# A change to a kernel

A Trainium2 kernel in raw Bass. Each change is traced through the code before it is run; then its result is given, and at the end why.

## The reference

~~~python
import numpy as np
import jax
import jax.numpy as jnp
def _softmax(x, axis=-1):
    return jax.nn.softmax(x, axis=axis)
def _gelu(x):
    return jax.nn.gelu(x, approximate=True)
def _silu(x):
    return jax.nn.silu(x)
def _sigmoid(x):
    return jax.nn.sigmoid(x)
def _layernorm(x, axis=-1, eps=1e-05):
    m = jnp.mean(x, axis=axis, keepdims=True)
    v = jnp.var(x, axis=axis, keepdims=True)
    return (x - m) / jnp.sqrt(v + eps)
def _scatter_add(tgt, idx, src, axis=0):
    return tgt.at[idx].add(src)
def _segment_sum(src, seg, n):
    return jax.ops.segment_sum(src, seg, n)
kernel_name = 'mk_cond_resid_d2_seqx_r8_608aa7'
def setup_inputs(seed: int=0):
    np.random.seed(seed)
    _w = jnp.asarray
    def _rec_inputs():
        import jax
        import jax.numpy as jnp
        _rk = jax.random.key(seed)
        x = 7.22e-05 + 1 * jax.random.normal(jax.random.fold_in(_rk, 1), (32, 32, 512), jnp.float32)
        _lenS = 32 - jax.random.randint(jax.random.fold_in(_rk, 7), (32,), 0, max(1, 32 // 4) + 1, jnp.int32)
        _lenS2 = 32 - jax.random.randint(jax.random.fold_in(_rk, 8), (32,), 0, max(1, 32 // 4) + 1, jnp.int32)
        itok_B_2_6 = jax.random.randint(jax.random.fold_in(_rk, 11), (32,), 2, 7, jnp.int32)
        itok_B_8_3872 = jax.random.randint(jax.random.fold_in(_rk, 12), (32,), 8, 3873, jnp.int32)
        return (x, itok_B_2_6, itok_B_8_3872)
    x, itok_B_2_6, itok_B_8_3872 = _rec_inputs()
    def _L0_cond_setup():
        import jax, jax.numpy as jnp
        import numpy as np
        B, N, H, F = (4, 64, 512, 1376)
        L, R, RANK = (1, 16, 16)
        SCALE = 0.5
        key = jax.random.key(seed)
        ks = jax.random.split(key, 12)
        nrm = lambda k, shape, fan: jax.random.normal(k, shape, jnp.float32) * fan ** (-0.5)
        inp = {'x': jax.random.normal(ks[0], (B, N, H), jnp.float32), 'W_gate': nrm(ks[1], (F, H), H), 'W_up': nrm(ks[2], (F, H), H), 'W_down': nrm(ks[3], (H, F), F), 'A_gate': nrm(ks[4], (L, R, RANK, H), H), 'B_gate': nrm(ks[5], (L, R, F, RANK), RANK), 'A_up': nrm(ks[6], (L, R, RANK, H), H), 'B_up': nrm(ks[7], (L, R, F, RANK), RANK), 'A_down': nrm(ks[8], (L, R, RANK, F), F), 'B_down': nrm(ks[9], (L, R, H, RANK), RANK), 'lora_indices': jax.random.randint(ks[10], (B,), 0, R), 'layer_idx': 0}
        return inp
    _L0_cond_all = _L0_cond_setup()
    _L0_cond_in = {k: v for k, v in _L0_cond_all.items() if k in ('W_gate', 'W_up', 'W_down', 'A_gate', 'B_gate', 'A_up', 'B_up', 'A_down', 'B_down')}
    del _L0_cond_all
    def _L1_cond_setup():
        import math
        import jax, jax.numpy as jnp
        import numpy as np
        H, N, B, L = (32, 64, 16, 512)
        DT_MIN, DT_MAX = (0.001, 0.1)
        def _get_kernel(log_dt, C, log_A_real, A_imag, length):
            Cc = C[..., 0] + 1j * C[..., 1]
            dt = jnp.exp(log_dt)
            A = -jnp.exp(log_A_real) + 1j * A_imag
            dtA = A * dt[:, None]
            P = dtA[:, :, None] * jnp.arange(length, dtype=jnp.float32)
            Cs = Cc * (jnp.exp(dtA) - 1.0) / A
            K = 2.0 * jnp.einsum('hn,hnl->hl', Cs, jnp.exp(P)).real
            return K
        key = jax.random.key(seed)
        ks = jax.random.split(key, 6)
        u = jax.random.normal(ks[0], (B, H, L), dtype=jnp.float32)
        length = jax.random.randint(ks[1], (B,), 0, L)
        log_dt = jax.random.uniform(ks[2], (H,), dtype=jnp.float32) * (math.log(DT_MAX) - math.log(DT_MIN)) + math.log(DT_MIN)
        C = jax.random.normal(ks[3], (H, N, 2), dtype=jnp.float32)
        log_A_real = jnp.log(0.5 * jnp.ones((H, N), dtype=jnp.float32))
        A_imag = math.pi * jnp.broadcast_to(jnp.arange(N, dtype=jnp.float32), (H, N))
        D = jax.random.normal(ks[4], (H,), dtype=jnp.float32)
        return {'u': u, 'length': length, 'log_dt': log_dt, 'C': C, 'log_A_real': log_A_real, 'A_imag': A_imag, 'D': D}
    _L1_cond_all = _L1_cond_setup()
    _L1_cond_in = {k: v for k, v in _L1_cond_all.items() if k in ('log_dt', 'C', 'log_A_real', 'A_imag', 'D')}
    del _L1_cond_all
    return {'x': x, 'itok_B_2_6': itok_B_2_6, 'itok_B_8_3872': itok_B_8_3872, 'L0_cond_W_gate': _L0_cond_in['W_gate'], 'L0_cond_W_up': _L0_cond_in['W_up'], 'L0_cond_W_down': _L0_cond_in['W_down'], 'L0_cond_A_gate': _L0_cond_in['A_gate'], 'L0_cond_B_gate': _L0_cond_in['B_gate'], 'L0_cond_A_up': _L0_cond_in['A_up'], 'L0_cond_B_up': _L0_cond_in['B_up'], 'L0_cond_A_down': _L0_cond_in['A_down'], 'L0_cond_B_down': _L0_cond_in['B_down'], 'L1_cond_log_dt': _L1_cond_in['log_dt'], 'L1_cond_C': _L1_cond_in['C'], 'L1_cond_log_A_real': _L1_cond_in['log_A_real'], 'L1_cond_A_imag': _L1_cond_in['A_imag'], 'L1_cond_D': _L1_cond_in['D']}
def reference(x, itok_B_2_6, itok_B_8_3872, L0_cond_W_gate, L0_cond_W_up, L0_cond_W_down, L0_cond_A_gate, L0_cond_B_gate, L0_cond_A_up, L0_cond_B_up, L0_cond_A_down, L0_cond_B_down, L1_cond_log_dt, L1_cond_C, L1_cond_log_A_real, L1_cond_A_imag, L1_cond_D):
    import jax
    import jax.numpy as jnp
    def _L0_cond_ref(x, W_gate, W_up, W_down, A_gate, B_gate, A_up, B_up, A_down, B_down, lora_indices, layer_idx):
        import jax, jax.numpy as jnp
        import numpy as np
        B, N, H, F = (4, 64, 512, 1376)
        L, R, RANK = (1, 16, 16)
        SCALE = 0.5
        def lora_add(base, inp, A, B):
            Ab = A[layer_idx][lora_indices]
            Bb = B[layer_idx][lora_indices]
            t = jnp.einsum('bri,bni->bnr', Ab, inp)
            return base + jnp.einsum('bor,bnr->bno', Bb, t) * SCALE
        gate = lora_add(jnp.einsum('bnh,fh->bnf', x, W_gate), x, A_gate, B_gate)
        up = lora_add(jnp.einsum('bnh,fh->bnf', x, W_up), x, A_up, B_up)
        act = jax.nn.silu(gate) * up
        down = lora_add(jnp.einsum('bnf,hf->bnh', act, W_down), act, A_down, B_down)
        return down
    def _L1_cond_ref(u, length, log_dt, C, log_A_real, A_imag, D):
        import math
        import jax, jax.numpy as jnp
        import numpy as np
        H, N, B, L = (32, 64, 16, 512)
        DT_MIN, DT_MAX = (0.001, 0.1)
        def _get_kernel(log_dt, C, log_A_real, A_imag, length):
            Cc = C[..., 0] + 1j * C[..., 1]
            dt = jnp.exp(log_dt)
            A = -jnp.exp(log_A_real) + 1j * A_imag
            dtA = A * dt[:, None]
            P = dtA[:, :, None] * jnp.arange(length, dtype=jnp.float32)
            Cs = Cc * (jnp.exp(dtA) - 1.0) / A
            K = 2.0 * jnp.einsum('hn,hnl->hl', Cs, jnp.exp(P)).real
            return K
        Bq, Hq, Lq = u.shape
        mask = (jnp.arange(Lq) < length[:, None]).astype(u.dtype)
        u_m = u * mask[:, None, :]
        kernel = _get_kernel(log_dt, C, log_A_real, A_imag, Lq)
        n = 2 * Lq
        k_f = jnp.fft.rfft(kernel, n=n)
        u_f = jnp.fft.rfft(u_m, n=n)
        y = jnp.fft.irfft(u_f * k_f, n=n)[..., :Lq]
        y = y + u_m * D[:, None]
        return y * mask[:, None, :]
    x = x + _L0_cond_ref(x, L0_cond_W_gate, L0_cond_W_up, L0_cond_W_down, L0_cond_A_gate, L0_cond_B_gate, L0_cond_A_up, L0_cond_B_up, L0_cond_A_down, L0_cond_B_down, itok_B_2_6, 0)
    x = x + _L1_cond_ref(x, itok_B_8_3872, L1_cond_log_dt, L1_cond_C, L1_cond_log_A_real, L1_cond_A_imag, L1_cond_D)
    return x
_drawn_inputs = setup_inputs
def setup_inputs(seed=0):
    import zlib
    import numpy as np
    out = dict(_drawn_inputs(seed))
    spreads = {'L1_cond_log_A_real': (-0.6931471824645996, 0.2)}
    factors = {}
    for name, (base, spread) in spreads.items():
        noise = np.random.default_rng([zlib.crc32(name.encode()), seed]).standard_normal(out[name].shape)
        drawn = base * np.exp(spread * noise) if base else spread * noise
        out[name] = jnp.asarray(drawn.astype(out[name].dtype))
    for name, factor in factors.items():
        out[name] = (out[name] * factor).astype(out[name].dtype)
    return out
~~~

## The kernel

This version passes the check below. Parts that the changes do not touch are left out, as marked.

~~~python
import math
from contextlib import ExitStack
import numpy as np
import concourse.bass as bass
from concourse import mybir
from concourse.alu_op_type import AluOpType as ALU
F32 = mybir.dt.float32
F32R = mybir.dt.float32r
I32 = mybir.dt.int32
ACT = mybir.ActivationFunctionType
P = 128
NB, NN, H, F = 32, 32, 512, 1376
WARM = 3
WD_FIRST = 3
RANK, NAD = 16, 16
LORA_SCALE = 0.5
FC = -(-F // P)
KC = H // P
GB = P // RANK
NG = NB // GB
GT = GB * NN
TOK = NB * NN
HT = TOK // 2
NPART = (FC + 1) // 2
MODES = 64
PB = 2
LA, LJ = 16, 32
PAD = P
QN = 4
NQ = 4
HN = QN // 2
SBUF0 = 16512
C_J, C_PHE, C_PHU, C_PHV, C_RANK, C_BLOCK, C_POS = 0, 32, 34, 36, 38, 39, 47
NCONST = C_POS + KC
LOG2E = 1.0 / math.log(2.0)
LN2_HI, LN2_LO = 0.693145751953125, 1.42860676533018518e-06
INV_2PI = 1.0 / (2.0 * math.pi)
PI2_1 = 6.28125
PI2_2 = 2.0 * math.pi - PI2_1
PI_IN = 3.1415925
ROUND = 1.5 * 2.0 ** 23
def constants():
    c = np.zeros((P, NCONST), np.float32)
    p = np.arange(P)
    imag = p // MODES
    c[:, C_J:C_J + LJ] = np.arange(LJ)
    for col, turns in ((C_PHE, (0.25, 0.0)), (C_PHU, (0.25, 0.5)), (C_PHV, (0.0, 0.25))):
        c[:, col] = np.array(turns)[imag]
        c[:, col + 1] = np.array(turns)[imag] * 2.0 * math.pi
    c[:, C_RANK] = p % RANK
    c[:, C_BLOCK:C_BLOCK + GB] = LORA_SCALE * (p[:, None] // RANK == np.arange(GB))
    c[:, C_POS:C_POS + KC] = (P - 1 - p[:, None]) + P * np.arange(KC)
    return c
def program(nc, x_t, x_rev, w_gu, w_d, a_gu, a_d, b_gu, b_d, idx_row, ints, params, skip, consts, out):
    ctx = ExitStack()
    with ctx:
        def sem(name):
            return ctx.enter_context(nc.semaphore(name))
        def at(name, kib, shape, dt=F32):
            return nc.alloc_sbuf_tensor_at(name, shape, dt, offset=SBUF0 + int(kib * 1024))
        ctx.enter_context(nc.sbuf_tensor("slab", [P, (207 * 1024) // 4], F32))
# ... lines 62 to 66 left out
        toep = [at(f"toep{q}", 8 * q, [P, QN, H]) for q in range(NQ)]
# ... lines 68 to 72 left out
        ha_hi = [at("ha_hi0", 72, [P, HT], F32R), at("ha_hi1", 56, [P, HT], F32R)]
        ha_lo = [at("ha_lo0", 76, [P, HT], F32R), at("ha_lo1", 60, [P, HT], F32R)]
        hs = [at(f"hs{s}", 80 + 4 * s, [P, 2, HT]) for s in range(2)]
        hb_hi = [at(f"hb_hi{s}", 64 + 4 * s, [P, HT], F32R) for s in range(2)]
        hb_lo = [at(f"hb_lo{s}", 66 + 4 * s, [P, HT], F32R) for s in range(2)]
        wd_raw = at("wd_raw", 32, [P, FC, H])
        trev = [at(f"trev{s}", 130 + 8 * s, [P, QN, H]) for s in range(2)]
        conv_tmp = [at(f"conv_tmp{s}", 80 + 2 * s, [P, HN, KC * NB]) for s in range(2)]
        t_mask = at("t_mask", 88, [P, 2, TOK])
        silu = [at(f"silu{s}", 88 + 4 * s, [P, TOK]) for s in range(2)]
        td_mask = at("td_mask", 88, [P, TOK])
        k_sb = at("k_sb", 92, [P, NN // 4, LA])
        ssm_e = at("ssm_e", 96, [P, NN, LJ])
        ssm_g = at("ssm_g", 100, [P, NN, LA])
# ... lines 87 to 90 left out
        x1 = at("x1", 102, [P, NN, KC, NB])
# ... lines 92 to 100 left out
        x_res = at("x_res", 178, [P, KC, TOK])
# ... lines 102 to 109 left out
        mask = at("mask", 203.25, [P, KC, NB])
        lens_f = at("lens_f", 203.75, [P, NB])
        zeros = at("zeros", 204, [NN, PAD])
        junk = at("junk", 204.5, [NN, 1])
        block_sb = at("block_sb", 205, [P, GB // PB, NN, PB])
        skip_sb = at("skip_sb", 206, [P, NN // 4, LA])
        ang_g = at("ang_g", 114, [P, 2 * NN * LA])
        turn_g = at("turn_g", 118, [P, 2 * NN * LA])
        warm = at("warm", 56, [P, HT])
        amp_g = at("amp_g", 199, [P, NN * LA])
        banks = ctx.enter_context(nc.psum_tensor("banks", [P, 8, HT], F32))
        k_pad = nc.dram_tensor("k_pad", (NN, PAD + H), F32, kind="Internal").ap()
        d_ints = sem("d_ints")
        d_small = sem("d_small")
# ... lines 124 to 136 left out
        d_t = [sem(f"d_t{q}") for q in range(NQ)]
        d_out = sem("d_out")
# ... lines 139 to 160 left out
        hl_done = sem("hl_done")
# ... lines 162 to 170 left out
        bdh_done = sem("bdh_done")
        bdl_done = sem("bdl_done")
        y_done = sem("y_done")
        x1_done = sem("x1_done")
        bank_free = sem("bank_free")
        conv_done = sem("conv_done")
        rev_done = sem("rev_done")
        out_ready = sem("out_ready")
        k_mm = sem("k_mm")
        k_ready = sem("k_ready")
        dve_chain = sem("dve_chain")
        pool_chain = sem("pool_chain")
        s_rates = sem("s_rates")
# ... lines 184 to 191 left out
        def by_k(w, k0, k1):
            return w[:].rearrange("p (g k) f -> p g k f", k=KC)[:, :, k0:k1, :]
        def spread(ap, dims):
            return bass.AP(tensor=ap.tensor, offset=ap.offset, ap=[list(ap.ap[0])] + dims)
        names = ("are dt x_ k_ r_ p_ s_ ai cr ci ar th r1 ra ea tnh sh sn em cm zre zim den rden "
# ... lines 197 to 202 left out
        def small(name, width=1):
            return sm[:, slot[name]:slot[name] + width, :].rearrange("p a b -> p (a b)")
        def c_col(i):
            return cst[:, i:i + 1]
        @block.sync
        def _(sp):
            def load_toeplitz(q, turn_):
                first = k_pad[0:1, 0:1]
                src = bass.AP(tensor=first.tensor, offset=(turn_ * NQ + q) * QN * (PAD + H) + PAD - (P - 1),
                              ap=[[1, P], [PAD + H, QN], [1, H]])
                sp.dma_start(toep[q][:], src).then_inc(d_t[q], 16)
            sp.dma_start(by_k(w_raw[0], 0, 1), by_k(w_gu[0], 0, 1)).then_inc(d_first, 16)
            sp.dma_start(x_raw[:, 0, 0:HT], x_t[:, 0, 0:HT]).then_inc(d_x_first, 16)
            sp.dma_start(x_raw[:, 0, HT:TOK], x_t[:, 0, HT:TOK]).then_inc(d_x[0], 16)
            sp.dma_start(idx_sb[:], idx_row).then_inc(d_idx, 16)
            sp.dma_start(by_k(w_raw[0], 1, KC), by_k(w_gu[0], 1, KC)).then_inc(d_w[0], 16)
            for k in range(1, KC):
                sp.dma_start(x_raw[:, k, :], x_t[:, k, :]).then_inc(d_x[k], 16)
            sp.wait_ge(d_idx, 16)
            def gather_a(batches):
                _, ads = nc.values_load_multi_w_load_instructions(
                    idx_sb[0:1, batches], engines=[mybir.EngineType.SP], min_val=0, max_val=NAD - 1,
                    skip_runtime_bounds_check_because="an adaptor's index")
                for b, ad in zip(range(batches.start, batches.stop), ads):
                    sp.dma_start(agu_raw[:, b:b + 1, :, :].rearrange("p b r c -> p b (r c)"),
                                 a_gu[bass.ds(ad, 1), :, :].rearrange("o p c -> p o c")).then_inc(d_agu[b // GB], 16)
            gather_a(slice(0, GB))
            sp.dma_start(ints_sb[:], ints).then_inc(d_ints, 16)
            sp.dma_start(cst[:], consts).then_inc(d_ints, 16)
            sp.dma_start(w_raw[1][:], w_gu[1]).then_inc(d_w[1], 16)
            gather_a(slice(2 * GB, 3 * GB))
            sp.dma_start(sm[:, 0:5, :].rearrange("p a b -> p (a b)"), params).then_inc(d_small, 16)
            sp.dma_start(skip_sb[:], skip).then_inc(d_small, 16)
            gather_a(slice(NB - GB // 2, NB))
            def load_w(j, s):
                sp.wait_ge(wh_done, j - 1)
                sp.wait_ge(wl_done, j - 1)
                sp.dma_start(w_raw[s][:], w_gu[bass.ds(j, 1)].rearrange("o p c f -> p (o c) f")).then_inc(d_w[s], 16)
            with sp.Fori(0, 3) as i:
                load_w(2 * i + 2, 0)
# ... lines 243 to 246 left out
            with sp.Fori(0, NG) as g:
# ... lines 248 to 250 left out
                for i, ad in enumerate(ads):
                    sp.dma_start(ad_raw[:, bass.ds(g * GB + i, 1), :],
                                 a_d[bass.ds(ad, 1), :, :].rearrange("o p c -> p o c")).then_inc(d_ad, 16)
            load_w(9, 1)
            load_w(10, 0)
            sp.wait_ge(bh_done, FC)
            sp.wait_ge(bl_done, FC)
            sp.wait_ge(gu_done, FC - 1)
            sp.dma_start(wd_raw[:, 0:WD_FIRST, :], w_d[:, 0:WD_FIRST, :]).then_inc(d_wd[0], 16)
            sp.dma_start(wd_raw[:, WD_FIRST:FC, :], w_d[:, WD_FIRST:FC, :]).then_inc(d_wd[1], 16)
            sp.wait_ge(gu_done, FC)
            sp.dma_start(x_res[:], x_rev).then_inc(d_xres, 16)
            sp.wait_ge(zeros_ready, 1)
            sp.dma_start(k_pad[:, 0:PAD], zeros[:]).then_inc(d_kpad, 16)
# ... lines 265 to 267 left out
                             k_sb[t * LJ:(t + 1) * LJ]).then_inc(d_kpad, 16)
            sp.wait_ge(d_kpad, 16 * 5)
            sp.wait_ge(down_used, FC)
            for q in range(NQ):
                load_toeplitz(q, 0)
            for q in range(NQ):
                sp.wait_ge(rev_done, q + 1)
                load_toeplitz(q, 1)
            cuts = list(range(0, NN, QN)) + [NN - HN, NN]
            for n0, n1 in zip(cuts, cuts[1:]):
                sp.wait_ge(out_ready, n1 // HN)
                sp.dma_start(out[:, n0:n1, :],
                             x1[:, n0:n1, :, :].rearrange("p n c b -> p n (c b)")).then_inc(d_out, 16)
            sp.wait_ge(d_out, 16 * (len(cuts) - 1))
        @block.gpsimd
        def _(pool):
            chain = [0]
            def link(ins):
                chain[0] += 1
                ins.then_inc(pool_chain, 1)
                pool.wait_ge(pool_chain, chain[0])
            def gather_part(part):
                for g in range(NG):
                    nc.gpsimd.indirect_dma_start(
                        out=b_raw[:, part, g, :], out_offset=None, in_=b_gu,
                        in_offset=bass.IndirectOffsetOnAxis(ap=rows[:, part, g:g + 1], axis=0)).then_inc(d_b, 16)
            def split_w(j, s):
                pool.wait_ge(wh_done, j + 1)
                if not (isinstance(j, int) and j < 2):
                    pool.wait_ge(w_used, j - 1)
                nc.gpsimd.tensor_tensor(w_lo[s][:], w_raw[s][:], w_hi[s][:].bitcast(F32),
                                        ALU.subtract).then_inc(wl_done, 1)
# ... lines 300 to 353 left out
            def split_wd(u, j, s):
                pool.wait_ge(wdh_done, u + 1)
                if u < 2:
                    pool.wait_ge(s_e, 2)
                else:
                    pool.wait_ge(down_used, u - 1)
                nc.gpsimd.tensor_tensor(wd_lo[s][:], wd_raw[:, bass.ds(j, 1), :].rearrange("p o c -> p (o c)"), wd_hi[s][:].bitcast(F32),
                                        ALU.subtract).then_inc(wdl_done, 1)
# ... lines 362 to 377 left out
        def _(act):
            act.wait_ge(zeros_ready, 1)
            nc.scalar.activation(junk[:], zeros[:, 0:1], ACT.Exp)
            def split_w(j, s):
                if isinstance(j, int):
                    act.wait_ge(d_w[s], 16 * (j // 2 + 1))
                if not (isinstance(j, int) and j < 2):
                    act.wait_ge(w_used, j - 1)
                nc.scalar.copy(w_hi[s][:], w_raw[s][:]).then_inc(wh_done, 1)
            def split_b(pair, s):
                act.wait_ge(d_b, 64 * (pair + 1))
                if not (isinstance(pair, int) and pair == 0):
                    act.wait_ge(gu_done, 2 * pair + s - 1)
                nc.scalar.copy(b_hi[s][:], b_raw[:, bass.ds(pair, 1), :, s * 2 * P:(s + 1) * 2 * P].rearrange(
                    "p o g c -> p (o g) c")).then_inc(bh_done, 1)
            def make_silu(j, s):
                act.wait_ge(gu_done, j + 1)
                if not (isinstance(j, int) and j < 2):
                    act.wait_ge(hid_done, j - 1)
                nc.scalar.activation(silu[s][:], banks[:, 4 * s:4 * s + 2, :].rearrange("p h t -> p (h t)"),
                                     ACT.Silu).then_inc(silu_done, 1)
            def split_x(k):
                act.wait_ge(d_x[k], 16)
                nc.scalar.copy(x_hi[:, k, :], x_raw[:, k, :]).then_inc(xh_done, 1)
# ... lines 402 to 456 left out
            def split_wd(u, j, s):
                if isinstance(u, int) and u in (0, WD_FIRST):
                    act.wait_ge(d_wd[u // WD_FIRST], 16)
                if isinstance(u, int) and u < 2:
                    act.wait_ge(s_e, 2)
                else:
                    act.wait_ge(down_used, u - 1)
                nc.scalar.copy(wd_hi[s][:], wd_raw[:, bass.ds(j, 1), :].rearrange("p o c -> p (o c)")).then_inc(wdh_done, 1)
            def copy_ad(j, s):
                if isinstance(j, int) and j < 2:
                    act.wait_ge(d_ad, 16 * NB)
                    act.wait_ge(bl_done, 8)
                    act.wait_ge(bh_done, 8)
                else:
                    act.wait_ge(down_used, j - 1)
                nc.scalar.copy(ad_rows[s][:].rearrange("p (b r) -> p b r", r=RANK),
                               ad_raw[:, :, bass.ds(j * RANK, RANK)]).then_inc(ad_done, 1)
            def split_ha(j, s):
                if isinstance(j, int) and j == 0:
                    act.wait_ge(w_used, 10)
                elif isinstance(j, int) and j == 1:
                    act.wait_ge(gu_done, FC)
                else:
                    act.wait_ge(down_used, j - 1)
                act.wait_ge(hid_done, j + 1)
                nc.scalar.copy(ha_hi[s][:], hid[:, 0, bass.ds(j * HT, HT)]).then_inc(hh_done, 1)
            def split_a(j, s):
                copy_ad(j, s)
                split_ha(j, s)
                split_wd(j, j, s)
# ... lines 487 to 495 left out
            for g in range(NG):
                nc.scalar.copy(bd_hi[:, g, :], bd_raw[:, g, :]).then_inc(bdh_done, 1)
                split_a(5 + g, (5 + g) % 2)
            split_a(9, 1)
            split_a(10, 0)
            def split_b_unit(j, s):
                if isinstance(j, int) and j < 2:
                    act.wait_ge(w_used, FC)
                else:
                    act.wait_ge(down_used, j + 10)
                nc.scalar.copy(hb_hi[s][:], hid[:, 1, bass.ds(j * HT, HT)]).then_inc(hh_done, 1)
            split_b_unit(0, 0)
            split_wd(FC, 0, 1)
            act.wait_ge(tdm_done, 1)
            nc.scalar.copy(td_hi[:], td_mask[:]).then_inc(tdh_done, 1)
            split_b_unit(1, 1)
            split_wd(FC + 1, 1, 0)
            with act.Fori(0, 4) as i:
                split_b_unit(2 * i + 2, 0)
                split_wd(2 * i + FC + 2, 2 * i + 2, 1)
                split_b_unit(2 * i + 3, 1)
                split_wd(2 * i + FC + 3, 2 * i + 3, 0)
            split_b_unit(10, 0)
            split_wd(2 * FC - 1, FC - 1, 1)
            act.wait_ge(hl_done, 2 * FC)
            for t in range(2 * NQ):
                act.wait_ge(d_t[t % NQ], 16 * (t // NQ + 1))
                if t >= 2:
                    act.wait_ge(conv_done, 2 * (t - 1))
                nc.scalar.copy(trev[t % 2][:].rearrange("p n (d q) -> p (n d) q", q=P),
                               toep[t % NQ][:].rearrange("p n (d q) -> p (n d) q", q=P)[:, :, ::-1],
                               ).then_inc(rev_done, 1)
        @block.vector
        def _(dve):
            v = nc.vector
            chain = [0]
            def link(ins):
                chain[0] += 1
                ins.then_inc(dve_chain, 1)
                dve.wait_ge(dve_chain, chain[0])
            def split_x(k):
                dve.wait_ge(xh_done, k + 1)
                v.tensor_tensor(x_lo[:, k, :], x_raw[:, k, :], x_hi[:, k, :].bitcast(F32),
                                ALU.subtract).then_inc(xl_done, 1)
            v.memset(zeros[:], 0.0).then_inc(zeros_ready, 1)
            v.memset(warm[:], 0.0).then_inc(warm_ready, 1)
            def low(dst, raw, hi):
                return v.tensor_tensor(dst, raw, hi.bitcast(F32), ALU.subtract)
            dve.wait_ge(first_hi, 1)
            low(by_k(w_lo[0], 0, 1), by_k(w_raw[0], 0, 1), by_k(w_hi[0], 0, 1)).then_inc(first_lo, 1)
            dve.wait_ge(first_hi, 2)
            low(x_lo[:, 0, 0:HT], x_raw[:, 0, 0:HT], x_hi[:, 0, 0:HT]).then_inc(first_lo, 1)
            dve.wait_ge(xh_done, 1)
            low(x_lo[:, 0, HT:TOK], x_raw[:, 0, HT:TOK], x_hi[:, 0, HT:TOK]).then_inc(xl_done, 1)
            dve.wait_ge(wh_done, 1)
            low(by_k(w_lo[0], 1, KC), by_k(w_raw[0], 1, KC), by_k(w_hi[0], 1, KC)).then_inc(wl_done, 1)
# ... lines 552 to 563 left out
            def keep_own(dst, src, groups):
                return v.tensor_tensor(
                    dst.rearrange("p (g q c) -> p g q c", g=groups, q=GB // PB),
                    spread(src, [[PB * NN, groups], [0, GB // PB], [1, PB * NN]]),
                    spread(block_sb[:], [[0, groups], [PB * NN, GB // PB], [1, PB * NN]]), ALU.mult)
            def mask_t(i):
                half, gu = i // 2, i % 2
                hb = slice(half * HT, (half + 1) * HT)
                dve.wait_ge(la_done, 2 * (half + 1))
                keep_own(t_mask[:, gu, hb], banks[:, 4 + half, gu * PB * NN * 2:(gu + 1) * PB * NN * 2],
                         2).then_inc(tm_done, 1)
                dve.wait_ge(th_done, i + 1)
                v.tensor_tensor(t_lo[:, gu, hb], t_mask[:, gu, hb], t_hi[:, gu, hb].bitcast(F32),
                                ALU.subtract).then_inc(tl_done, 1)
# ... lines 578 to 581 left out
            def split_b(pair, s_):
                dve.wait_ge(bh_done, 2 * pair + s_ + 1)
                if not (isinstance(pair, int) and pair == 0):
                    dve.wait_ge(gu_done, 2 * pair + s_ - 1)
                v.tensor_tensor(b_lo[s_][:], b_raw[:, bass.ds(pair, 1), :, s_ * 2 * P:(s_ + 1) * 2 * P].rearrange(
                    "p o g c -> p (o g) c"), b_hi[s_][:].bitcast(F32), ALU.subtract).then_inc(bl_done, 1)
            split_b(0, 0)
            split_b(0, 1)
            def make_hid(j, s_):
                dve.wait_ge(silu_done, j + 1)
                v.tensor_tensor(hid[:, :, bass.ds(j * HT, HT)], silu[s_][:].rearrange("p (h t) -> p h t", h=2),
                                banks[:, 4 * s_ + 2:4 * s_ + 4, :], ALU.mult).then_inc(hid_done, 1)
            make_hid(0, 0)
            make_hid(1, 1)
            split_b(1, 0)
            split_b(1, 1)
            link(v.tensor_copy(lens_f[:], ints_sb[:, 0:NB]))
            link(v.tensor_tensor(mask[:], spread(lens_f[:], [[0, KC], [1, NB]]),
                                 spread(cst[:, C_POS:C_POS + KC], [[1, KC], [0, NB]]), ALU.is_gt))
            dve.wait_ge(d_small, 32)
            xx, kk, rr, pp, ee = (small(n, 2) for n in ("ldt", "k0", "r0", "p0", "e0"))
            link(v.tensor_scalar(kk, xx, LOG2E, ROUND, ALU.mult, ALU.add))
            link(v.tensor_scalar(kk, kk, ROUND, -126.0, ALU.subtract, ALU.max))
            link(v.tensor_scalar(kk, kk, 127.0, None, ALU.min))
            link(v.scalar_tensor_tensor(rr, kk, -LN2_HI, xx, ALU.mult, ALU.add))
            link(v.scalar_tensor_tensor(rr, kk, -LN2_LO, rr, ALU.mult, ALU.add))
# ... lines 608 to 612 left out
            def reduce_turns(r, x, k, turns=None):
                if turns is None:
                    link(v.tensor_scalar(k, x, INV_2PI, ROUND, ALU.mult, ALU.add))
                    link(v.tensor_scalar(k, k, ROUND, None, ALU.subtract))
                else:
                    link(v.tensor_scalar(k, x, INV_2PI, turns, ALU.mult, ALU.add))
                    link(v.tensor_scalar(k, k, ROUND, ROUND, ALU.add, ALU.subtract))
                link(v.scalar_tensor_tensor(r, k, -PI2_1, x, ALU.mult, ALU.add))
                link(v.scalar_tensor_tensor(r, k, -PI2_2, r, ALU.mult, ALU.add))
# ... lines 622 to 630 left out
            def phase(seg, col):
                link(v.tensor_scalar(seg, seg, c_col(col), PI_IN, ALU.add, ALU.min))
# ... lines 633 to 684 left out
            def copy_h(j, s_):
                if isinstance(j, int) and j < 2:
                    dve.wait_ge(wl_done, FC)
                else:
                    dve.wait_ge(down_used, j - 1)
                v.tensor_copy(hs[s_][:], hid[:, :, bass.ds(j * HT, HT)]).then_inc(hs_done, 1)
            def split_ha(j, s_):
                dve.wait_ge(hh_done, j + 1)
                v.tensor_tensor(ha_lo[s_][:], hid[:, 0, bass.ds(j * HT, HT)], ha_hi[s_][:].bitcast(F32),
                                ALU.subtract).then_inc(hl_done, 1)
            def split_a(j, s_):
                copy_h(j, s_)
                split_ha(j, s_)
            split_a(0, 0)
            for half in range(2):
                dve.wait_ge(silu_done, FC + half)
                v.tensor_tensor(hid[:, half, (FC - 1) * HT:FC * HT], silu[0][:, half * HT:(half + 1) * HT],
                                banks[:, 2 + half, :], ALU.mult).then_inc(hid_done, 1)
            dve.wait_ge(k_mm, 1)
            v.tensor_tensor(k_sb[:], banks[:, 6, 0:NN // 4 * LA].rearrange("p (h a) -> p h a", a=LA), skip_sb[:],
                            ALU.add).then_inc(k_ready, 1)
            with dve.Fori(0, 5) as i:
                split_a(2 * i + 1, 1)
                split_a(2 * i + 2, 0)
            dve.wait_ge(wdl_done, FC)
            def split_hb(j, s_):
                dve.wait_ge(hh_done, FC + j + 1)
                v.tensor_tensor(hb_lo[s_][:], hid[:, 1, bass.ds(j * HT, HT)], hb_hi[s_][:].bitcast(F32),
                                ALU.subtract).then_inc(hl_done, 1)
                dve.wait_ge(wdh_done, FC + j + 1)
                v.tensor_tensor(wd_lo[1 - s_][:], wd_raw[:, bass.ds(j, 1), :].rearrange("p o c -> p (o c)"),
                                wd_hi[1 - s_][:].bitcast(F32), ALU.subtract).then_inc(wdl_done, 1)
            def residual(half, c, bank, n0=0, n1=NN):
                dve.wait_ge(y_done, half * KC + c + 1)
                ins = v.tensor_tensor(
                    x1[:, n0:n1, c, half * 2 * GB:(half + 1) * 2 * GB].rearrange("p n (q b) -> p q n b", b=PB),
                    banks[:, bank, :].rearrange("p (q n b) -> p q n b", n=NN, b=PB)[:, :, n0:n1, :],
                    x_res[:, c, half * HT:(half + 1) * HT].rearrange("p (q n b) -> p q n b", n=NN, b=PB)[
                        :, :, n0:n1, :], ALU.add)
                ins.then_inc(x1_done if half else bank_free, 1)
            split_hb(0, 0)
            dve.wait_ge(td_done, 1)
            keep_own(td_mask[:], banks[:, 4, 0:NG * PB * NN], NG).then_inc(tdm_done, 1)
            dve.wait_ge(tdh_done, 1)
            v.tensor_tensor(td_lo[:], td_mask[:], td_hi[:].bitcast(F32), ALU.subtract).then_inc(tdl_done, 1)
# ... lines 730 to 732 left out
                split_hb(2 + c, c % 2)
                residual(0, c, c)
            split_hb(6, 0)
            with dve.Fori(0, 2) as i:
                split_hb(2 * i + 7, 1)
                split_hb(2 * i + 8, 0)
            for c in range(KC - 1):
                residual(1, c, 4 + c)
            residual(1, KC - 1, 4 + KC - 1, 0, QN)
            residual(1, KC - 1, 4 + KC - 1, QN, NN)
            with dve.Fori(0, 2) as it:
                for u in range(2 * NQ):
                    dve.wait_ge(conv_done, 2 * NQ * it + u + 1)
                    n0 = bass.ds(2 * NQ * HN * it + HN * u, HN)
                    tmp = conv_tmp[u % 2]
                    v.tensor_tensor(tmp[:], banks[:, u % NQ, 0:HN * P].rearrange("p (n c) -> p n c", n=HN),
                                    spread(mask[:], [[0, HN], [1, KC * NB]]), ALU.mult).then_inc(bank_free, 1)
                    dve.wait_ge(bank_free, KC + 2 * NQ * it + u + 1)
                    x1n = x1[:, n0, :, :].rearrange("p n c b -> p n (c b)")
                    v.tensor_tensor(x1n, x1n, tmp[:], ALU.add).then_inc(out_ready, 1)
        @block.tensor
        def _(pe):
            mm = nc.tensor.matmul
            def three(dst, st_hi, st_lo, mv_hi, mv_lo, start, stop):
                mm(dst, st_hi, mv_hi, start=start, stop=False)
                mm(dst, st_hi, mv_lo, start=False, stop=False)
                return mm(dst, st_lo, mv_hi, start=False, stop=stop)
            def dense(s, half, gu):
                for k in range(KC):
                    c = gu * KC + k
                    hb = slice(half * HT, (half + 1) * HT)
                    last = three(banks[:, 4 * s + 2 * gu + half, :], w_hi[s][:, c, :], w_lo[s][:, c, :],
                                 x_hi[:, k, hb], x_lo[:, k, hb], k == 0, False)
                return last
            def lora(s):
                for half in range(2):
                    for gu in range(2):
                        for gg in range(2):
                            g = 2 * half + gg
                            last = three(banks[:, 4 * s + 2 * gu + half, gg * GT:(gg + 1) * GT],
                                         b_hi[s][:, g, gu * P:(gu + 1) * P], b_lo[s][:, g, gu * P:(gu + 1) * P],
                                         t_hi[:, gu, g * GT:(g + 1) * GT], t_lo[:, gu, g * GT:(g + 1) * GT],
                                         False, gg == 1)
                last.then_inc(gu_done, 1)
# ... lines 777 to 826 left out
            def chunk(j, s):
                pe.wait_ge(wh_done, j + 1)
                pe.wait_ge(wl_done, j + 1)
                pe.wait_ge(hid_done, j - 1)
                for half in range(2):
                    for gu in range(2):
                        last = dense(s, half, gu)
                last.then_inc(w_used, 1)
                pe.wait_ge(bh_done, j + 1)
                pe.wait_ge(bl_done, j + 1)
                lora(s)
# ... lines 838 to 848 left out
            def down(s, half_bank, order, mv_hi, mv_lo, s_w, start, waits=()):
                for n, c in enumerate(order):
                    if n < len(waits) and waits[n] is not None:
                        pe.wait_ge(*waits[n])
                    last = three(banks[:, half_bank + c, :], wd_hi[s_w][:, c * P:(c + 1) * P],
                                 wd_lo[s_w][:, c * P:(c + 1) * P], mv_hi, mv_lo, start, False)
                last.then_inc(down_used, 1)
# ... lines 856 to 879 left out
            def unit_b(j, s, first=False):
                pe.wait_ge(hh_done, FC + j + 1)
                pe.wait_ge(hl_done, FC + j + 1)
                pe.wait_ge(wdh_done, FC + j + 1)
                pe.wait_ge(wdl_done, FC + j + 1)
                waits = ((k_ready, 1), None, (tdm_done, 1)) if first else ()
                down(s, 4, (2, 3, 0, 1), hb_hi[s][:], hb_lo[s][:], 1 - s, first, waits)
            def lora_down(half):
                for c in range(KC):
                    for gg in range(2):
                        g = 2 * half + gg
                        if half == 0 and c == 0:
                            pe.wait_ge(bdh_done, NG)
                            pe.wait_ge(bdl_done, NG)
                        last = three(banks[:, 4 * half + c, gg * GT:(gg + 1) * GT], bd_hi[:, g, c * P:(c + 1) * P],
                                     bd_lo[:, g, c * P:(c + 1) * P], td_hi[:, g * GT:(g + 1) * GT],
                                     td_lo[:, g * GT:(g + 1) * GT], False, gg == 1)
                    last.then_inc(y_done, 1)
            unit_b(0, 0, first=True)
            pe.wait_ge(tdh_done, 1)
            pe.wait_ge(tdl_done, 1)
            lora_down(0)
            with pe.Fori(0, 5) as i:
                unit_b(2 * i + 1, 1)
                unit_b(2 * i + 2, 0)
            lora_down(1)
            pe.wait_ge(x1_done, KC)
            for u in range(NN // HN):
                pe.wait_ge(rev_done, u // 2 + 1)
                pe.wait_ge(bank_free, u + 1)
                if u == 2:
                    pe.wait_ge(x1_done, KC + 1)
                for n in range(HN):
                    src = x1[:, HN * u + n, :, :].rearrange("p c b -> p (c b)")
                    for d in range(KC):
                        last = mm(banks[:, u % NQ, n * P + d * NB:(n + 1) * P],
                                  trev[u // 2 % 2][:, HN * (u % 2) + n, d * P:(d + 1) * P],
                                  src[:, 0:(KC - d) * NB], start=(d == 0), stop=(d == KC - 1))
                last.then_inc(conv_done, 1)
def kernel(x, itok_B_2_6, itok_B_8_3872, L0_cond_W_gate, L0_cond_W_up, L0_cond_W_down, L0_cond_A_gate,
           L0_cond_B_gate, L0_cond_A_up, L0_cond_B_up, L0_cond_A_down, L0_cond_B_down, L1_cond_log_dt,
           L1_cond_C, L1_cond_log_A_real, L1_cond_A_imag, L1_cond_D):
    import concourse.bacc as bacc
    from concourse.bass_utils import run_bass_kernel_spmd
    def pad_f(a, axis, size=FC * P):
        width = [(0, 0)] * a.ndim
        width[axis] = (0, size - a.shape[axis])
        return np.pad(a, width)
    x = np.asarray(x)
    x_t = x.reshape(NB // PB, PB, NN, KC, P).transpose(4, 3, 0, 2, 1).reshape(P, KC, TOK)
    w = np.stack([pad_f(np.asarray(a), 0) for a in (L0_cond_W_gate, L0_cond_W_up)])
    w_gu = w.reshape(2, FC, P, KC, P).transpose(1, 4, 0, 3, 2).reshape(FC, P, 2 * KC, P)
    w_d = pad_f(np.asarray(L0_cond_W_down), 1).T.reshape(FC, P, KC, P)[..., ::-1].transpose(1, 0, 2, 3)
    w_d = w_d.reshape(P, FC, H)
    a = np.stack([np.asarray(L0_cond_A_gate)[0], np.asarray(L0_cond_A_up)[0]])
    a_gu = a.reshape(2, NAD, RANK, KC, P).transpose(1, 4, 2, 0, 3).reshape(NAD, P, RANK * 2 * KC)
    a_d = pad_f(np.asarray(L0_cond_A_down)[0], 2).reshape(NAD, RANK, FC, P).transpose(0, 3, 2, 1)
    a_d = a_d.reshape(NAD, P, FC * RANK)
    b = np.stack([pad_f(np.asarray(m)[0], 1, 2 * NPART * P) for m in (L0_cond_B_gate, L0_cond_B_up)])
    b_gu = b.reshape(2, NAD, NPART, 2, P, RANK).transpose(2, 1, 5, 3, 0, 4).reshape(NPART * NAD * RANK, 4 * P)
    b_d = np.asarray(L0_cond_B_down)[0].transpose(0, 2, 1).reshape(NAD * RANK, KC, P)[..., ::-1]
    b_d = b_d.reshape(NAD * RANK, H)
    idx = np.asarray(itok_B_2_6)
    ints = np.concatenate([np.tile(np.asarray(itok_B_8_3872), (P, 1)),
                           np.repeat(idx.reshape(NG, GB).T, RANK, axis=0)], axis=1)
    c = np.asarray(L1_cond_C)
    rates = np.stack([np.tile(np.asarray(L1_cond_log_dt), (MODES, 1)), np.asarray(L1_cond_log_A_real).T,
                      np.asarray(L1_cond_A_imag).T, c[:, :, 0].T, c[:, :, 1].T], axis=1)
    params = np.concatenate([rates, rates], axis=0).reshape(P, 5 * NN)
    skip = np.zeros((4, LJ, NN // 4, LA), np.float32)
    skip[:, 0, :, 0] = np.asarray(L1_cond_D).reshape(4, NN // 4)
    skip = skip.reshape(P, NN // 4, LA)
    nc = bacc.Bacc("TRN2", target_bir_lowering=False, num_devices=1)
    arrays, args = {}, []
    for name, v in (("x_t", x_t), ("x_rev", x_t[::-1]), ("w_gu", w_gu), ("w_d", w_d), ("a_gu", a_gu), ("a_d", a_d), ("b_gu", b_gu),
                    ("b_d", b_d), ("idx_row", idx.reshape(1, NB)), ("ints", ints), ("params", params),
                    ("skip", skip), ("consts", constants())):
        v = np.ascontiguousarray(v)
        arrays[name] = v
        args.append(nc.dram_tensor(name, v.shape, mybir.dt.from_np(v.dtype), kind="ExternalInput").ap())
    out = nc.dram_tensor("out", (P, NN, KC * NB), F32, kind="ExternalOutput").ap()
    program(nc, *args, out)
    r = run_bass_kernel_spmd(nc, [arrays], core_ids=[0])
    y = r.results[0]["out"][::-1]
    return y.reshape(P, NN, KC, NB).transpose(3, 1, 2, 0).reshape(NB, NN, H)
~~~

## The check

Each version is built for the chip and then run in the instruction-level simulator with its race detector on. The run must end, and the outputs must be finite and agree with the reference within bounds. A version can fail by a data race, a semaphore race, a deadlock, NaN or inf, wrong values, a read of memory that it has not written, or a refusal by the build. The simulator fills memory that was never written with NaN and refuses most reads of bytes that still belong to an earlier tile.

## Change 1, to the kernel above

~~~diff
--- before.py
+++ after.py
@@ -28,7 +28,7 @@
 PAD = P
 QN = 4
 NQ = 4
-HN = QN // 2
+STEPS = NN // QN
 SBUF0 = 16512
 C_J, C_PHE, C_PHU, C_PHV, C_RANK, C_BLOCK, C_POS = 0, 32, 34, 36, 38, 39, 47
 NCONST = C_POS + KC
@@ -51,7 +51,7 @@
     c[:, C_BLOCK:C_BLOCK + GB] = LORA_SCALE * (p[:, None] // RANK == np.arange(GB))
     c[:, C_POS:C_POS + KC] = (P - 1 - p[:, None]) + P * np.arange(KC)
     return c
-def program(nc, x_t, x_rev, w_gu, w_d, a_gu, a_d, b_gu, b_d, idx_row, ints, params, skip, consts, out):
+def program(nc, x_t, x_rev, w_gu, w_d, a_gu, a_d, b_gu, b_d, idx_row, ints, params, skip, eye, consts, out):
     ctx = ExitStack()
     with ctx:
         def sem(name):
@@ -76,8 +76,8 @@
         hb_hi = [at(f"hb_hi{s}", 64 + 4 * s, [P, HT], F32R) for s in range(2)]
         hb_lo = [at(f"hb_lo{s}", 66 + 4 * s, [P, HT], F32R) for s in range(2)]
         wd_raw = at("wd_raw", 32, [P, FC, H])
-        trev = [at(f"trev{s}", 130 + 8 * s, [P, QN, H]) for s in range(2)]
-        conv_tmp = [at(f"conv_tmp{s}", 80 + 2 * s, [P, HN, KC * NB]) for s in range(2)]
+        conv_tmp = [at(f"conv_tmp{s}", 80 + 2 * s, [P, QN, KC, NB]) for s in range(2)]
+        conv_sb = [at(f"conv_sb{s}", 84 + 2 * s, [P, H]) for s in range(2)]
         t_mask = at("t_mask", 88, [P, 2, TOK])
         silu = [at(f"silu{s}", 88 + 4 * s, [P, TOK]) for s in range(2)]
         td_mask = at("td_mask", 88, [P, TOK])
@@ -113,6 +113,7 @@
         junk = at("junk", 204.5, [NN, 1])
         block_sb = at("block_sb", 205, [P, GB // PB, NN, PB])
         skip_sb = at("skip_sb", 206, [P, NN // 4, LA])
+        eye_sb = at("eye_sb", 206.5, [P, P])
         ang_g = at("ang_g", 114, [P, 2 * NN * LA])
         turn_g = at("turn_g", 118, [P, 2 * NN * LA])
         warm = at("warm", 56, [P, HT])
@@ -174,7 +175,8 @@
         x1_done = sem("x1_done")
         bank_free = sem("bank_free")
         conv_done = sem("conv_done")
-        rev_done = sem("rev_done")
+        sum_copied = sem("sum_copied")
+        back_done = sem("back_done")
         out_ready = sem("out_ready")
         k_mm = sem("k_mm")
         k_ready = sem("k_ready")
@@ -233,6 +235,7 @@
             gather_a(slice(2 * GB, 3 * GB))
             sp.dma_start(sm[:, 0:5, :].rearrange("p a b -> p (a b)"), params).then_inc(d_small, 16)
             sp.dma_start(skip_sb[:], skip).then_inc(d_small, 16)
+            sp.dma_start(eye_sb[:], eye).then_inc(d_small, 16)
             gather_a(slice(NB - GB // 2, NB))
             def load_w(j, s):
                 sp.wait_ge(wh_done, j - 1)
@@ -271,14 +274,16 @@
             for q in range(NQ):
                 load_toeplitz(q, 0)
             for q in range(NQ):
-                sp.wait_ge(rev_done, q + 1)
+                sp.wait_ge(conv_done, q + 1)
                 load_toeplitz(q, 1)
-            cuts = list(range(0, NN, QN)) + [NN - HN, NN]
-            for n0, n1 in zip(cuts, cuts[1:]):
-                sp.wait_ge(out_ready, n1 // HN)
-                sp.dma_start(out[:, n0:n1, :],
-                             x1[:, n0:n1, :, :].rearrange("p n c b -> p n (c b)")).then_inc(d_out, 16)
-            sp.wait_ge(d_out, 16 * (len(cuts) - 1))
+            for t in range(STEPS - 1):
+                sp.wait_ge(out_ready, t + 1)
+                sp.dma_start(out[:, t * QN:(t + 1) * QN, :, :], x1[:, t * QN:(t + 1) * QN, :, :]).then_inc(d_out, 16)
+            for half in range(2):
+                cs = slice(half * KC // 2, (half + 1) * KC // 2)
+                sp.wait_ge(out_ready, STEPS + half)
+                sp.dma_start(out[:, NN - QN:NN, cs, :], x1[:, NN - QN:NN, cs, :]).then_inc(d_out, 16)
+            sp.wait_ge(d_out, 16 * (STEPS + 1))
         @block.gpsimd
         def _(pool):
             chain = [0]
@@ -517,14 +522,18 @@
                 split_wd(2 * i + FC + 3, 2 * i + 3, 0)
             split_b_unit(10, 0)
             split_wd(2 * FC - 1, FC - 1, 1)
-            act.wait_ge(hl_done, 2 * FC)
-            for t in range(2 * NQ):
-                act.wait_ge(d_t[t % NQ], 16 * (t // NQ + 1))
+            def copy_sums(t, l0, l1):
+                nc.scalar.copy(conv_sb[t % 2][:, l0:l1].rearrange("p (c l) -> p c l", l=P),
+                               banks[:, t % 2, l0:l1].rearrange("p (c l) -> p c l", l=P)[:, :, ::-1],
+                               ).then_inc(sum_copied, 1)
+            for t in range(STEPS):
+                act.wait_ge(conv_done, t + 1)
                 if t >= 2:
-                    act.wait_ge(conv_done, 2 * (t - 1))
-                nc.scalar.copy(trev[t % 2][:].rearrange("p n (d q) -> p (n d) q", q=P),
-                               toep[t % NQ][:].rearrange("p n (d q) -> p (n d) q", q=P)[:, :, ::-1],
-                               ).then_inc(rev_done, 1)
+                    act.wait_ge(back_done, t - 1)
+                if t < STEPS - 1:
+                    copy_sums(t, 0, H)
+            for half in range(2):
+                copy_sums(STEPS - 1, half * H // 2, (half + 1) * H // 2)
         @block.vector
         def _(dve):
             v = nc.vector
@@ -598,7 +607,7 @@
             link(v.tensor_copy(lens_f[:], ints_sb[:, 0:NB]))
             link(v.tensor_tensor(mask[:], spread(lens_f[:], [[0, KC], [1, NB]]),
                                  spread(cst[:, C_POS:C_POS + KC], [[1, KC], [0, NB]]), ALU.is_gt))
-            dve.wait_ge(d_small, 32)
+            dve.wait_ge(d_small, 48)
             xx, kk, rr, pp, ee = (small(n, 2) for n in ("ldt", "k0", "r0", "p0", "e0"))
             link(v.tensor_scalar(kk, xx, LOG2E, ROUND, ALU.mult, ALU.add))
             link(v.tensor_scalar(kk, kk, ROUND, -126.0, ALU.subtract, ALU.max))
@@ -714,13 +723,13 @@
                 dve.wait_ge(wdh_done, FC + j + 1)
                 v.tensor_tensor(wd_lo[1 - s_][:], wd_raw[:, bass.ds(j, 1), :].rearrange("p o c -> p (o c)"),
                                 wd_hi[1 - s_][:].bitcast(F32), ALU.subtract).then_inc(wdl_done, 1)
-            def residual(half, c, bank, n0=0, n1=NN):
+            def residual(half, c, bank):
                 dve.wait_ge(y_done, half * KC + c + 1)
                 ins = v.tensor_tensor(
-                    x1[:, n0:n1, c, half * 2 * GB:(half + 1) * 2 * GB].rearrange("p n (q b) -> p q n b", b=PB),
-                    banks[:, bank, :].rearrange("p (q n b) -> p q n b", n=NN, b=PB)[:, :, n0:n1, :],
-                    x_res[:, c, half * HT:(half + 1) * HT].rearrange("p (q n b) -> p q n b", n=NN, b=PB)[
-                        :, :, n0:n1, :], ALU.add)
+                    x1[:, :, c, half * 2 * GB:(half + 1) * 2 * GB].rearrange("p n (q b) -> p q n b", b=PB),
+                    banks[:, bank, :].rearrange("p (q n b) -> p q n b", n=NN, b=PB),
+                    x_res[:, c, half * HT:(half + 1) * HT].rearrange("p (q n b) -> p q n b", n=NN, b=PB),
+                    ALU.add)
                 ins.then_inc(x1_done if half else bank_free, 1)
             split_hb(0, 0)
             dve.wait_ge(td_done, 1)
@@ -736,20 +745,21 @@
             with dve.Fori(0, 2) as i:
                 split_hb(2 * i + 7, 1)
                 split_hb(2 * i + 8, 0)
-            for c in range(KC - 1):
+            for c in range(KC):
                 residual(1, c, 4 + c)
-            residual(1, KC - 1, 4 + KC - 1, 0, QN)
-            residual(1, KC - 1, 4 + KC - 1, QN, NN)
-            with dve.Fori(0, 2) as it:
-                for u in range(2 * NQ):
-                    dve.wait_ge(conv_done, 2 * NQ * it + u + 1)
-                    n0 = bass.ds(2 * NQ * HN * it + HN * u, HN)
-                    tmp = conv_tmp[u % 2]
-                    v.tensor_tensor(tmp[:], banks[:, u % NQ, 0:HN * P].rearrange("p (n c) -> p n c", n=HN),
-                                    spread(mask[:], [[0, HN], [1, KC * NB]]), ALU.mult).then_inc(bank_free, 1)
-                    dve.wait_ge(bank_free, KC + 2 * NQ * it + u + 1)
-                    x1n = x1[:, n0, :, :].rearrange("p n c b -> p n (c b)")
-                    v.tensor_tensor(x1n, x1n, tmp[:], ALU.add).then_inc(out_ready, 1)
+            def add_masked(t, i, c0, c1, bank):
+                dve.wait_ge(back_done, i + 1)
+                tmp = conv_tmp[t % 2][:, :, c0:c1, :]
+                v.tensor_tensor(
+                    tmp, banks[:, bank, :].rearrange("p (c n b) -> p n c b", c=KC, n=QN)[:, :, c0:c1, :],
+                    spread(mask[:, c0:c1, :], [[0, QN], [NB, c1 - c0], [1, NB]]), ALU.mult).then_inc(bank_free, 1)
+                dve.wait_ge(bank_free, KC + i + 1)
+                x1n = x1[:, t * QN:(t + 1) * QN, c0:c1, :]
+                v.tensor_tensor(x1n, x1n, tmp, ALU.add).then_inc(out_ready, 1)
+            for t in range(STEPS - 1):
+                add_masked(t, t, 0, KC, 2 + t % 2)
+            for half in range(2):
+                add_masked(STEPS - 1, STEPS - 1 + half, half * KC // 2, (half + 1) * KC // 2, 3 + half)
         @block.tensor
         def _(pe):
             mm = nc.tensor.matmul
@@ -903,19 +913,33 @@
                 unit_b(2 * i + 1, 1)
                 unit_b(2 * i + 2, 0)
             lora_down(1)
-            pe.wait_ge(x1_done, KC)
-            for u in range(NN // HN):
-                pe.wait_ge(rev_done, u // 2 + 1)
-                pe.wait_ge(bank_free, u + 1)
-                if u == 2:
-                    pe.wait_ge(x1_done, KC + 1)
-                for n in range(HN):
-                    src = x1[:, HN * u + n, :, :].rearrange("p c b -> p (c b)")
-                    for d in range(KC):
-                        last = mm(banks[:, u % NQ, n * P + d * NB:(n + 1) * P],
-                                  trev[u // 2 % 2][:, HN * (u % 2) + n, d * P:(d + 1) * P],
-                                  src[:, 0:(KC - d) * NB], start=(d == 0), stop=(d == KC - 1))
+            def conv(t):
+                q, turn_ = t % NQ, t // NQ
+                pe.wait_ge(d_t[q], 16 * (turn_ + 1))
+                if t >= 2:
+                    pe.wait_ge(sum_copied, t - 1)
+                for c in range(KC):
+                    if t == 0:
+                        pe.wait_ge(x1_done, c + 1)
+                    for n in range(QN):
+                        last = mm(banks[n * NB:(n + 1) * NB, t % 2, c * P:H], x1[:, t * QN + n, c, :],
+                                  toep[q][:, n, 0:H - c * P], start=(c == 0), stop=(c == KC - 1))
                 last.then_inc(conv_done, 1)
+            def bring_back(t, i, c0, c1, bank):
+                pe.wait_ge(sum_copied, i + 1)
+                if t >= 2:
+                    pe.wait_ge(bank_free, KC + t - 1)
+                for c in range(c0, c1):
+                    last = nc.tensor.transpose(banks[:, bank, c * P:(c + 1) * P],
+                                               conv_sb[t % 2][:, c * P:(c + 1) * P], eye_sb[:])
+                last.then_inc(back_done, 1)
+            pe.wait_ge(d_small, 48)
+            conv(0)
+            for t in range(1, STEPS):
+                conv(t)
+                bring_back(t - 1, t - 1, 0, KC, 2 + (t - 1) % 2)
+            for half in range(2):
+                bring_back(STEPS - 1, STEPS - 1 + half, half * KC // 2, (half + 1) * KC // 2, 3 + half)
 def kernel(x, itok_B_2_6, itok_B_8_3872, L0_cond_W_gate, L0_cond_W_up, L0_cond_W_down, L0_cond_A_gate,
            L0_cond_B_gate, L0_cond_A_up, L0_cond_B_up, L0_cond_A_down, L0_cond_B_down, L1_cond_log_dt,
            L1_cond_C, L1_cond_log_A_real, L1_cond_A_imag, L1_cond_D):
@@ -953,12 +977,12 @@
     arrays, args = {}, []
     for name, v in (("x_t", x_t), ("x_rev", x_t[::-1]), ("w_gu", w_gu), ("w_d", w_d), ("a_gu", a_gu), ("a_d", a_d), ("b_gu", b_gu),
                     ("b_d", b_d), ("idx_row", idx.reshape(1, NB)), ("ints", ints), ("params", params),
-                    ("skip", skip), ("consts", constants())):
+                    ("skip", skip), ("eye", np.eye(P, dtype=np.float32)), ("consts", constants())):
         v = np.ascontiguousarray(v)
         arrays[name] = v
         args.append(nc.dram_tensor(name, v.shape, mybir.dt.from_np(v.dtype), kind="ExternalInput").ap())
-    out = nc.dram_tensor("out", (P, NN, KC * NB), F32, kind="ExternalOutput").ap()
+    out = nc.dram_tensor("out", (P, NN, KC, NB), F32, kind="ExternalOutput").ap()
     program(nc, *args, out)
     r = run_bass_kernel_spmd(nc, [arrays], core_ids=[0])
     y = r.results[0]["out"][::-1]
-    return y.reshape(P, NN, KC, NB).transpose(3, 1, 2, 0).reshape(NB, NN, H)
+    return y.transpose(3, 1, 2, 0).reshape(NB, NN, H)
~~~

### Trace

**Step 1: hunks in order.**
- `HN` goes; `STEPS = NN // QN` = 8.
- `program` gains `eye`.
- `trev` (130–146 KiB) goes; `conv_tmp` becomes `[P, QN, KC, NB]`; `conv_sb` arrives at 84 and 86 KiB.
- `eye_sb` at 206.5 KiB.
- `rev_done` is replaced by `sum_copied` and `back_done`.
- SP loads `eye` (`d_small`), reloads `toep` on `conv_done`, and stores nine pieces of `out`.
- ACT: reversal of `toep` goes; `copy_sums` from banks 0/1 arrives.
- DVE: `d_small` wait 32 → 48; `residual` is no longer split; `add_masked` reads banks 2, 3, 4.
- PE: `conv` into banks 0/1, `bring_back` into banks 2, 3, 4.
- Host: `eye` input, 4-D `out`.

**Step 2: space.** `skip_sb` is 8·16·4 = 512 B, so it ends at 206.5. `eye_sb` is 128·4 = 512 B and ends at 207, exactly the slab's end. In bytes, 16512 + 207·1024 = 228480, below the 229376 active bytes of a partition. `conv_tmp` is 4·4·32·4 = 2048 B: 80–82 and 82–84. `conv_sb` is 512·4 = 2048 B: 84–86 and 86–88. Nothing spills into 88.

**Step 3: old contents of 80–88.** `hs0` and `hs1` lie there, written by DVE in `copy_h`; their consumer is in lines left out (partly left out: unit_a). ACT first writes `conv_sb` after `act.wait_ge(conv_done, t + 1)`, and DVE first writes `conv_tmp` after `back_done`. Both increments come from PE instructions behind all `unit_b` work. The Trainium skill's TensorE page says matmuls end in program order, so earlier PE reads are over.

**Step 4: eye.** Three DMAs now add to `d_small`: 48. The printed DVE wait is 48 and PE has `pe.wait_ge(d_small, 48)` before the first transpose. Neither accepts a partial total. Any other wait on it would be in unprinted lines.

**Step 5: the arithmetic of conv.** `toep[q][p, n, j]` holds k[p + j − 127]. Partition p of `x1` holds position 127 − p of chunk c. The product summed over p is Σ x[l]·k[j − l], with j counted from the chunk's start, and it goes to `c * P:H`. For c = 0 it covers 512 columns; c = 3 uses 128 columns of `toep` and writes 384:512. Shapes agree: stationary [128, 32], moving [128, 512 − 128c], output [32, 512 − 128c]. The former input was unmasked too; causality and the final mask make that harmless.

**Step 6: does one `start` damage another n's sum?** Order is c outer, n inner, so four groups are open in one bank. Each n writes partitions 32n to 32n + 31, one whole quadrant. The Trainium skill's PSUM page gives the zero region as the bank times the written quadrants and says groups in different quadrants of one bank are independent. At c = 0 each group sets all 512 columns; c = 1, 2, 3 accumulate there. Starts 0/32/64/96 are valid column tiles, and all use the same full row span, so the row-tile collision does not arise.

**Step 7: layout after conv.** Partition is (n, b), column l in natural order. `copy_sums` reverses each 128-column block with `[:, :, ::-1]`, staying inside the block. The transpose of block c gives partition 127 − l and columns (n, b) at `c * P`. `"p (c n b) -> p n c b"` matches. The mask spread has steps 0, `NB`, 1 from offset `c0 * NB`; `C_POS` is 127 − p + 128c, the same reversal. Host `y.transpose(3, 1, 2, 0)` yields b, n, c, p after the flip. Values agree.

**Step 8: first writes of banks 0–3.** conv(0) writes bank 0 after `x1_done` ≥ 1, with no `bank_free` wait. Has `residual(0, 0)` finished reading bank 0, and are the half-0 columns of `x1` written? All `residual(0, c)` precede `residual(1, 0)` on DVE. The skill's DVE queue is strict FIFO, but issue alone is not completion; its VectorE page adds that after each op the next normally starts only once the pipe empties, with an exception for instructions not held. More directly, the old first unit read all half-0 columns after `x1_done` ≥ 4 and `bank_free` ≥ 1, so residual(0,1..3) were ordered for it only through a later DVE increment. That version passed the race check, so this form of order is accepted. The same edge covers banks 1, 2, 3. Bank 4's last reader, `residual(1, 0)`, is counted directly.

**Step 9: PE and ACT counts.** Trips t = 0, 1: conv into banks 0 and 1. conv(2) into bank 0 waits `sum_copied` ≥ 1, which is copy 0. conv(5) into bank 1 waits 4: copies 0–3. conv(7) waits 6: copies through 5, the last reader of bank 1. ACT at t = 2 rewrites `conv_sb[0]` after `back_done` ≥ 1; at t = 7 after 6, so transposes of t = 5 are done. The two last copies raise `sum_copied` to 8 and 9, which `bring_back` asks for with i = 7 and 8. Each half is 256 columns, chunks 0–1 then 2–3. Indices close.

**Step 10: banks 2–4.** `bring_back(2)` into bank 2 waits `bank_free` ≥ 5: four residuals plus add 0. `bring_back(6)` waits 9, so add 4 has read bank 2. The last pair waits 10: add 5 has read bank 3. Half 0 goes to bank 3, half 1 to bank 4, so DVE reading half 0 meets no PE write in its bank. ACT reads only banks 0/1, and conv(t + 1) uses the other of those two. No collision.

**Step 11: DVE and SP.** The masked product is linked by `bank_free` ≥ KC + i + 1 before `tmp` is read. Writing `x1` for t follows `back_done` t + 1, hence conv(t). The final two use i = 7 and 8. `out_ready` ends at 9; SP waits 1..7, 8, 9, and `d_out` 144 = 16·9. `toep[q]` is reloaded after `conv_done` q + 1, its only reader of that turn; conv(4) then wants 32 on `d_t[0]`.

**Step 12: is there a cycle?** conv(1) needs no copy; `bring_back(0)` needs copy 0, which needs conv(0). Conv(4) needs SP's reload, which needs only conv(0). SP reaches its stores after the reloads, and no compute waits for a store. No cycle.

**Step 13: operands.** The multiply takes one PSUM input with three free dims; the output is fp32 SBUF. ACT reads fp32 PSUM with a negative step. Transpose input, identity and output are all fp32, 128 by 128. DMA touches only SBUF and DRAM. Nothing here breaks a stated rule.

**Step 14: forecast.** No fault was found. The riskiest new access is conv(0)'s write of bank 0 without a `bank_free` wait, closed by `pe.wait_ge(x1_done, c + 1)` behind the DVE's ordered residuals. The quadrant-wise accumulation is next, closed by 32-row outputs. The version should pass.

Verdict before the run: it passes the check (chance of passing: 85 in 100).

### Result

The version passed the check.

## Why change 1 passed

A near version gave wrong values:

~~~text
output 0 (32, 32, 512): relative error 1.209e+00 (under 2e-2 is asked for); farthest at (15, 25, 196): 1.8820502758026123 for 25.392744064331055
~~~

From that version to this one (the hunks that bear on the fault; 6 others are left out):

~~~diff
--- before.py
+++ after.py
@@ -523,13 +523,16 @@
             split_b_unit(10, 0)
             split_wd(2 * FC - 1, FC - 1, 1)
+            def copy_sums(t, l0, l1):
+                nc.scalar.copy(conv_sb[t % 2][:, l0:l1].rearrange("p (c l) -> p c l", l=P),
+                               banks[:, t % 2, l0:l1].rearrange("p (c l) -> p c l", l=P)[:, :, ::-1],
+                               ).then_inc(sum_copied, 1)
             for t in range(STEPS):
                 act.wait_ge(conv_done, t + 1)
                 if t >= 2:
-                    act.wait_ge(flip_done, t - 1)
+                    act.wait_ge(back_done, t - 1)
                 if t < STEPS - 1:
-                    nc.scalar.copy(conv_sb[t % 2][:], banks[:, t % 2, :]).then_inc(sum_copied, 1)
+                    copy_sums(t, 0, H)
             for half in range(2):
-                ls = slice(half * H // 2, (half + 1) * H // 2)
-                nc.scalar.copy(conv_sb[(STEPS - 1) % 2][:, ls], banks[:, (STEPS - 1) % 2, ls]).then_inc(sum_copied, 1)
+                copy_sums(STEPS - 1, half * H // 2, (half + 1) * H // 2)
         @block.vector
         def _(dve):
@@ -929,13 +932,13 @@
                 for c in range(c0, c1):
                     last = nc.tensor.transpose(banks[:, bank, c * P:(c + 1) * P],
-                                               conv_sb[t % 2][:, c * P:(c + 1) * P], flip_sb[:])
-                last.then_inc(flip_done, 1)
+                                               conv_sb[t % 2][:, c * P:(c + 1) * P], eye_sb[:])
+                last.then_inc(back_done, 1)
             pe.wait_ge(d_small, 48)
             conv(0)
             for t in range(1, STEPS):
                 conv(t)
-                flip_back(t - 1, t - 1, 0, KC, 2 + (t - 1) % 2)
+                bring_back(t - 1, t - 1, 0, KC, 2 + (t - 1) % 2)
             for half in range(2):
-                flip_back(STEPS - 1, STEPS - 1 + half, half * KC // 2, (half + 1) * KC // 2, 3 + half)
+                bring_back(STEPS - 1, STEPS - 1 + half, half * KC // 2, (half + 1) * KC // 2, 3 + half)
 def kernel(x, itok_B_2_6, itok_B_8_3872, L0_cond_W_gate, L0_cond_W_up, L0_cond_W_down, L0_cond_A_gate,
            L0_cond_B_gate, L0_cond_A_up, L0_cond_B_up, L0_cond_A_down, L0_cond_B_down, L1_cond_log_dt,
@@ -975,5 +978,5 @@
     for name, v in (("x_t", x_t), ("x_rev", x_t[::-1]), ("w_gu", w_gu), ("w_d", w_d), ("a_gu", a_gu), ("a_d", a_d), ("b_gu", b_gu),
                     ("b_d", b_d), ("idx_row", idx.reshape(1, NB)), ("ints", ints), ("params", params),
-                    ("skip", skip), ("flip", np.eye(P, dtype=np.float32)[::-1]), ("consts", constants())):
+                    ("skip", skip), ("eye", np.eye(P, dtype=np.float32)), ("consts", constants())):
         v = np.ascontiguousarray(v)
         arrays[name] = v
~~~

The riskiest point is the 128-position reversal. `x1`, `x_res` and `mask` keep position 127 − p on partition p, while `conv` leaves natural positions l in PSUM columns. The line that keeps it right is `banks[:, t % 2, l0:l1].rearrange("p (c l) -> p c l", l=P)[:, :, ::-1]`: ScalarE reverses each chunk's columns before the transpose against `eye_sb`, so l lands on partition 127 − l.

The near version copied the sums unreversed and passed `flip_sb`, the reversed identity, to `nc.tensor.transpose`. The Trainium skill's TensorE page gives `out = in.T @ identity`. With the reversed matrix on the right, that product reverses the output's columns, here (n, b), and leaves l on partition l. If the transpose mode merely moves data, l is still unreversed. Either way sums meet the wrong `x1` and `mask` elements. That matches finite values with relative error 1.209e+00. The message does not say which of the two readings the simulator follows. The deciding rule comes from the skill page and the layout in the code.

The accumulation in `conv` is sound because each n owns 32 partitions, one quadrant, so its `start` clears only its own bits. From t = 2 on, the reuse of banks 2 and 3 is guarded by `KC + t - 1`; their first writes, and bank 4's only transposes, come behind the `x1_done` waits in conv(0).

The trace in hindsight. The forecast was right. Step 7 decided it: it followed l through the in-block reversal, the transpose and the mask to partition 127 − l. The counts in steps 2, 9, 10 and 11 recompute: 228480 bytes, waits 4 and 6, `bank_free` 5, 9 and 10, `d_out` 144. Step 8 leaned partly on the former version's pass; the result settles that the simulator accepts the DVE order there, and nothing about the chip. Steps 3 and 4 rested partly on left-out lines, for `hs` readers and other `d_small` waits; the run found no fault in either.

To carry over. When a reversal is moved into a TensorE transpose, write out `out = in.T @ identity` and see which axis a permuted matrix would act on: on the right it reorders the output's columns, never its partitions.
